# A change to a kernel

A Trainium2 kernel in raw Bass. Each change is traced through the code before it is run; then its result is given, and at the end why.

## The inputs

The reference program's inputs, by name, type and shape:

~~~text
L0_attn_x: float32 [4, 1024, 256]
L0_attn_wq: float32 [256, 256]
L0_attn_bq: float32 [256]
L0_attn_wk: float32 [256, 256]
L0_attn_bk: float32 [256]
L0_attn_wv: float32 [256, 256]
L0_attn_bv: float32 [256]
L0_attn_wo: float32 [256, 256]
L0_attn_bo: float32 [256]
L0_ffn_wqkv: float32 [2, 256, 1536]
L0_ffn_q_scale: float32 [2, 64]
L0_ffn_k_scale: float32 [2, 64]
L0_ffn_wo: float32 [2, 512, 256]
L0_ffn_ln_g: float32 [2, 256]
L0_ffn_ln_b: float32 [2, 256]
L0_ffn_w1: float32 [2, 256, 1364]
L0_ffn_b1: float32 [2, 1364]
L0_ffn_w2: float32 [2, 682, 256]
L0_ffn_b2: float32 [2, 256]
~~~

## The kernel

This version passes the check below. Parts that the changes do not touch are left out, as marked.

~~~python
import concourse.bass as bass
import itertools
import numpy as np
from concourse import mybir
from contextlib import ExitStack
F32 = mybir.dt.float32
F32R = mybir.dt.float32r
BF16 = mybir.dt.bfloat16
ALU = mybir.AluOpType
ACT = mybir.ActivationFunctionType
AX = mybir.AxisListType
P = 128
B, T, D = 4, 1024, 256
KD = D // P
NT = T // P
CH = 512
NC = T // CH
# ... lines 18 to 27 left out
INNER = H2 * HD2
# ... lines 29 to 43 left out
    def __init__(self, sem, per, credit=0):
        self.sem, self.per, self.credit = sem, per, credit
    def of(self, iteration, item):
        return iteration * self.per + (item + 1 + self.credit)
# ... lines 48 to 59 left out
def prepare(nc, x_all, stacks, ident, neg_half, passed, a):
    with ExitStack() as ctx:
        sb = lambda name, shape, dt=F32: ctx.enter_context(nc.sbuf_tensor(name, shape, dt))
        ps = lambda name, shape: ctx.enter_context(nc.psum_tensor(name, shape, F32))
        sem = lambda name: ctx.enter_context(nc.semaphore(name))
# ... lines 65 to 75 left out
        xn_t = sb("xn_t", [P, KD, T])
# ... lines 77 to 81 left out
        v_ps = [ps(f"v_ps{i}", [P, CH]) for i in range(2)]
        qk_ps = [ps(f"qk_ps{i}", [P, CH]) for i in range(2)]
        weights_in = sem("weights_in")
        x_in = sem("x_in")
# ... lines 86 to 96 left out
        v_copied = Count(sem("v_copied"), NT, 2)
        NI = NC * 2 * KD
# ... lines 99 to 102 left out
        mid_ready = Count(sem("mid_ready"), NI, 2)
# ... lines 104 to 108 left out
        def _(sp):
            def load_x(b):
                if b >= 1:
                    sp.wait_ge(x_in, 16 * b)
                sp.dma_start(x_all[:, b * NT:(b + 1) * NT, :],
                             a["x"][b].rearrange("(t p) d -> p t d", p=P)).then_inc(x_in, 16)
# ... lines 115 to 130 left out
            for b in range(B):
                for t in range(NT):
                    sp.wait_ge(v_copied.sem, v_copied.of(b, t))
# ... lines 134 to 157 left out
        def _(dve):
            dve.sem_inc(xn_ready.sem, xn_ready.credit)
            dve.sem_inc(v_copied.sem, v_copied.credit)
            dve.sem_inc(high_ready.sem, high_ready.credit)
            dve.sem_inc(mid_ready.sem, mid_ready.credit)
# ... lines 163 to 165 left out
            def statistics(b, tiles):
                dve.wait_ge(x_in, b * 16 + 16)
# ... lines 168 to 184 left out
            def copy_v(b, t):
                dve.wait_ge(v_ready.sem, v_ready.of(b, t))
                dve.wait_ge(v_stored[t % 2], b * (16 * NT // 2) + 16 * (t // 2 + 1))
                dve.tensor_tensor(v_out[:, t % 2, :, 0:HD1], v_ps[t % 2][:, 0:D].rearrange("p (h d) -> p h d", h=H1),
                                  b_v[:, :].rearrange("p (h d) -> p h d", h=H1), ALU.add).then_inc(v_copied.sem, 1)
# ... lines 190 to 193 left out
            def mid_low(b, i):
                dve.wait_ge(rest_ready.sem, rest_ready.of(b, i))
                dve.tensor_copy(parts[:, i % 4, 1, :], rest[:, i % 4, :]).then_inc(mid_ready.sem, 1)
                dve.wait_ge(mid_ready.sem, mid_ready.of(b, i))
# ... lines 198 to 232 left out
        def _(pool):
            pool.sem_inc(rest_ready.sem, rest_ready.credit)
            def deviations(b):
                pool.wait_ge(averaged.sem, averaged.of(b, NT - 1))
                wait_apart(pool, passed, moved.sem, moved.of(b, -1))
                pool.tensor_scalar(var_eps[:, :], mean_var[:, :, 1], EPS, None, ALU.add).then_inc(var_ready.sem, 1)
# ... lines 239 to 281 left out
        def _(pe):
# ... lines 283 to 291 left out
            def project_v(b, t):
                pe.wait_ge(xn_t_ready.sem, xn_t_ready.of(b, t))
                pe.wait_ge(v_copied.sem, v_copied.of(b, t - 2))
                for k in range(KD):
                    mm = pe.matmul(v_ps[t % 2][:, 0:D], xn_t[:, k, t * P:(t + 1) * P], w_v[:, k, :],
# ... lines 297 to 350 left out
def causal_attention(nc, x_all, stacks, ident, ident_b, causal, passed, a):
    with ExitStack() as ctx:
        sb = lambda name, shape, dt=F32: ctx.enter_context(nc.sbuf_tensor(name, shape, dt))
        ps = lambda name: ctx.enter_context(nc.psum_tensor(name, [P, CH], F32))
        sem = lambda name: ctx.enter_context(nc.semaphore(name))
# ... lines 356 to 374 left out
        s_ps = [ps(f"s_ps{i}") for i in range(3)]
        o_ps, ot_ps = ps("o_ps"), ps("ot_ps")
        shift_ps = ot_ps
        def count(name, items, credit=0):
            return Count(sem(name), SLOTS * items, credit)
# ... lines 380 to 481 left out
        def _(pe):
# ... lines 483 to 486 left out
            def score_piece(group, i):
                slot, h, (qt, k0, kw) = group[1], i // NP, PIECES[i % NP]
                pe.wait_ge(piece_done.sem, when(piece_done, group, NP * HG, i - 3))
                pe.matmul(s_ps[i % 3][:, 0:kw], q_stack[0:STK, slot, h, qt * P:(qt + 1) * P],
# ... lines 491 to 573 left out
        def _(act):
# ... lines 575 to 589 left out
            def high_parts(l):
# ... lines 591 to 593 left out
                for i in range(4):
                    cols = slice(i * PIECE, (i + 1) * PIECE)
# ... lines 596 to 614 left out
        def _(dve):
            for c in (piece_done, att_ready):
                dve.sem_inc(c.sem, c.credit)
            def reduce_piece(group, i):
# ... lines 619 to 621 left out
                if k0 + kw == (qt + 1) * P:
                    dve.tensor_tensor_reduce(seen[:, i % 3, 0:kw], s_ps[i % 3][:, 0:kw], causal[:, CH - kw:CH], -1.0, BIG,
                                             ALU.add, ALU.min, result).then_inc(piece_done.sem, 1)
                else:
                    dve.tensor_reduce(result, s_ps[i % 3][:, 0:kw], AX.X, ALU.max, negate=True).then_inc(piece_done.sem, 1)
                if (i + 1) % (NP * HALF) == 0:
                    join(group, h // HALF)
            def join(group, half):
                h = slice(half * HALF, (half + 1) * HALF)
# ... lines 631 to 672 left out
        def _(pool):
# ... lines 674 to 681 left out
            def low_parts(l):
                for i in range(4):
                    cols = slice(i * PIECE, (i + 1) * PIECE)
# ... lines 685 to 687 left out
            def group_work(group, previous, following):
                for n in DIAGONAL:
# ... lines 690 to 694 left out
                    if n == DIAGONAL[TC - 1]:
                        for k in range(2):
                            x_tile = x_all[:, bass.ds((group[0] * SLOTS + group[1]) * 2 + k, 1), :]
                            pool.tensor_tensor(x_tile, x_tile, b_o[:, :].unsqueeze(1), ALU.add).then_inc(biased, 1)
# ... lines 699 to 701 left out
def project_causal(nc, x_all, ident, neg_half, passed, a):
    with ExitStack() as ctx:
        sb = lambda name, shape, dt=F32: ctx.enter_context(nc.sbuf_tensor(name, shape, dt))
        ps = lambda name: ctx.enter_context(nc.psum_tensor(name, [P, CH], F32))
        sem = lambda name: ctx.enter_context(nc.semaphore(name))
        count = lambda name, credit=0, per=NT: Count(sem(name), per, credit)
# ... lines 708 to 827 left out
        def _(pool):
            def deviation(b, t):
                wait_apart(pool, passed, averaged.sem, averaged.of(b, t))
                pool.tensor_scalar(var_eps[:, t % 2:t % 2 + 1], mean_var[:, t % 4, 1:2], EPS, None, ALU.add)\
# ... lines 832 to 841 left out
        def _(dve):
            for c in (x1_ready, xn_ready):
                dve.sem_inc(c.sem, c.credit)
            def residual(b, t):
                dve.wait_ge(y_ready.sem, y_ready.of(b, t))
                dve.wait_ge(x1_stored[t % 4], b * (16 * NT // 4) + 16 * (t // 4 + 1))
                dve.wait_ge(xn_ready.sem, xn_ready.of(b, t - 4))
                dve.tensor_tensor(x1[:, t % 4, :].unsqueeze(1), y_ps[t % 2][:, 0:D].unsqueeze(1),
                                  x_all[:, bass.ds(b * NT + t, 1), :], ALU.add).then_inc(x1_ready.sem, 1)
            def statistics(b, t):
                dve.wait_ge(x1_ready.sem, x1_ready.of(b, t))
                dve.bn_stats(stats[:, t % 2, :], x1[:, t % 4, :]).then_inc(counted.sem, 1)
            def average(b, t):
                wait_apart(dve, passed, counted.sem, counted.of(b, t))
                dve.bn_aggr(mean_var[:, t % 4, :], stats[:, t % 2, :]).then_inc(averaged.sem, 1)
            def normalise(b, t):
                dve.wait_ge(rstd_ready.sem, rstd_ready.of(b, t))
                dve.wait_ge(xt_ready.sem, xt_ready.of(b, t - 2))
                dve.tensor_scalar(xn[:, t % 2, :], x1[:, t % 4, :], mean_var[:, t % 4, 0:1], rstd[:, t % 4:t % 4 + 1],
                                  ALU.subtract, ALU.mult).then_inc(xn_ready.sem, 1)
            def step(b, tile):
                for stage, lag in ((residual, 0), (average, 2), (statistics, 1), (normalise, 3)):
                    if tile(lag) is not None:
                        stage(b, tile(lag))
            run(dve, step)
PAIRS = H2 // 2
PW = 2 * WIN
WPC = CH // WIN
UNITS = NT * PAIRS
GROUPS = UNITS // 2
AHEAD = 3
PARTS = ((0, 0), (0, 1), (1, 0))
GS = 3
XR = 2
KR = 4
# ... lines 877 to 882 stand in the diff
    return q // 2 * 2 + h, q % 2
def layers(nc, ident, neg_half, passed, a):
    with ExitStack() as ctx:
        sb = lambda name, shape, dt=F32: ctx.enter_context(nc.sbuf_tensor(name, shape, dt))
        sem = lambda name: ctx.enter_context(nc.semaphore(name))
        count = lambda name, per, credit=0: Count(sem(name), per, credit)
        qkv_ps = ctx.enter_context(nc.psum_tensor("qkv_ps", [P, 3 * CH], F32))
        turn_ps, s0, s1, pt_ps, o_ps = [ctx.enter_context(nc.psum_tensor(n, [P, CH], F32))
                                        for n in ("turn_ps2", "s2_ps0", "s2_ps1", "pt_ps2", "o_ps2")]
        q_ps, v_ps, s_ps = qkv_ps[:, 0:2 * CH], qkv_ps[:, 2 * CH:3 * CH], (s0, s1)
        ln_ps = (qkv_ps[:, 0:CH], qkv_ps[:, CH:2 * CH])
# ... lines 894 to 900 stand in the diff
        w_ffn = sb("w_ffn", [P, 2, WCOLS], F32R)
        w_up = lambda part, k, tile: w_ffn[:, part, (k * UT + tile) * P:(k * UT + tile + 1) * P]
        w_down = lambda part, j, m: w_ffn[:, part, DOWN0 + j * D + m * P:DOWN0 + j * D + (m + 1) * P]
        b_up = sb("b_up", [P, 2, HT])
        b_down = sb("b_down", [P, KD])
        ln_g = sb("ln_g", [P, KD])
        ln_b = sb("ln_b", [P, KD])
        head_scale = sb("head_scale", [P, 4, HD2])
        turn_by = sb("turn_by", [P, NT, 4, HD2])
        band = sb("band", [P, PW])
        x_in = sb("x_in", [P, KD, T + 1])
        x_mid = sb("x_mid", [P, KD, T + 1])
        squares = sb("squares", [P, 2 * INNER])
        inv_norm = sb("inv_norm", [P, 2 * H2])
        sum_sq = sb("sum_sq", [P, 2, 2 * H2])
        qn = sb("qn", [P, 2 * INNER])
        rot_c = sb("rot_c", [P, 2 * INNER])
        rot_s = sb("rot_s", [P, 2 * INNER])
        q_t = sb("q_t", [P, 2, PAIRS, P])
        k_t = sb("k_t", [P, PAIRS, KR * P])
        v_sb = sb("v_tok", [P, VR, INNER])
        raw_w = v_sb[:, :, :].rearrange("p r n -> p (r n)").rearrange("p (k n) -> p k n", k=KD)
        p_sb = sb("p_sb", [P, 4, 2, PW])
        negmax = sb("negmax2", [P, 4, 2])
        total = sb("total", [P, 2, PAIRS, 2])
        inv_total = sb("inv_total", [P, 2, PAIRS, 2])
        inv_wide = sb("inv_wide", [P, H2, HD2])
        p_t = sb("p_t", [P, 4, 2, 2, P])
        o_t = sb("o_t", [P, PAIRS, CH])
# ... lines 930 to 945 left out
        x_loaded = sem("x_loaded")
        w_high = count("wq_high", 3 * KD)
        w_low = count("wq_low", 3 * KD)
        x_high = count("x_high", NT)
        x_low = count("x_low", NT)
        tables_in = sem("tables_in")
        pads = sem("pads")
        scaled_tables = count("scaled_tables", 1, 1)
        q_ready = count("q_ready", NT)
        v_ready = count("v_ready2", NT, 1)
        squared = count("squared", NT, 1)
        v_copied = count("v_copied2", NT, 1)
        summed = count("summed2", NT)
        clamped = count("clamped", NT, 1)
        inv_ready = count("inv_ready", NT)
        qn_ready = count("qn_ready", NT, 1)
        cos_ready = count("cos_ready", NT, 1)
        sin_ready = count("sin_ready", 4 * NT, 4)
        rot_ready = count("rot_ready", NT, 2)
        turned = count("turned2", 2 * NT, 4)
        turn_copied = count("turn_copied", 2 * NT, 1)
        s_ready = count("s_ready2", UNITS, 8)
        s_masked = count("s_masked", 2 * UNITS, 4)
        exp_done = count("exp_done2", 2 * UNITS)
        inv_sum = count("inv_sum", NT, 2)
        widened = count("widened", NT)
        spread = count("spread", NT)
        o_scaled = count("o_scaled", NT)
        pt_ready = count("pt_ready", UNITS, 4)
# ... lines 975 to 982 stand in the diff
        var_ready = count("var_ready2", NC)
        rstd_ready = count("rstd_ready2", NC)
        hn_ready = count("hn_ready", NT)
        back_ready = count("back_ready", NC * KD, 1)
        hn_t_ready = count("hn_t_ready", NC * KD, 1)
        hn_t_split = count("hn_t_split", NC * KD, 1)
        up_ready = count("up_ready", NC * HT)
        gelu_done = count("gelu_done", NC * HT)
        hidden_ready = count("hidden_ready", NC * HT, 2)
        hidden_high = count("hidden_high", NC * HT)
        hidden_split = count("hidden_split", NC * HT, GS)
        down_ready = count("down_ready", NC * KD)
        out_ready = count("out_ready", NC * KD, 2)
        out_stored = [sem(f"out_stored{k}") for k in range(KD)]
        x1_in = sem("x1_in")
        fin_turned = count("fin_turned", 2 * NC)
        fin_added = count("fin_added", 2 * NC)
        fin_stored = sem("fin_stored")
        block = ctx.enter_context(nc.Block())
        @block.sync
        def _(sp):
            def load_qkv_weights(l):
                dmas = [(raw_w, a["wqkv"][l].rearrange("(k p) n -> p k n", p=P))]
                half = HD2 // 2
                for j, name in ((0, "q_scale"), (2, "k_scale")):
                    dmas += [(head_scale[:, j, :], a[name][l].partition_broadcast(P)),
                             (head_scale[:, j + 1, 0:half], a[name][l, half:HD2].partition_broadcast(P)),
                             (head_scale[:, j + 1, half:HD2], a[name][l, 0:half].partition_broadcast(P))]
                for dst, src in dmas:
                    sp.dma_start(dst, src).then_inc(qkv_weights_in, 16)
                return 16 * len(dmas)
            def load_ffn_weights(l):
                dmas = [(w_out[:, :, :], a["wo2"][l].rearrange("(k p) n -> p k n", p=P))]
# ... lines 1016 to 1025 left out
            def load_x(it):
# ... lines 1027 to 1029 left out
                for k in range(KD):
                    sp.dma_start(x_in[:, k, k:k + T], a["xt_scratch"][it % B, k]).then_inc(x_loaded, 16)
# ... lines 1032 to 1039 left out
                sp.dma_start(a["out"][it % B, c * CH:(c + 1) * CH, :].rearrange("(t p) d -> p t d", p=P),
                             fin[:, :, :]).then_inc(fin_stored, 16)
            for s in out_stored:
                sp.sem_inc(s, 16)
            def load_tables():
                sp.dma_start(turn_by[:, :, :, :].rearrange("p t j d -> p t (j d)"),
                             a["rotary"].rearrange("(t p) j d -> p t (j d)", p=P)).then_inc(tables_in, 16)
            load_x(0)
            per_layer = load_qkv_weights(0)
            load_tables()
            sp.wait_ge(x_loaded, 16 * KD)
            sp.wait_ge(qkv_weights_in, per_layer)
            sp.sem_inc(qkv_go.sem, 1)
            sp.wait_ge(tables_in, 16)
            sp.sem_inc(tables_go.sem, 1)
            per_layer_ffn = load_ffn_weights(0)
            for it in range(DEPTH * B):
                layer_ends = it == B - 1
                if it % B == 0:
                    sp.wait_ge(ffn_weights_in, per_layer_ffn * (it // B + 1))
                    sp.wait_ge(parts_in, 32 * (it // B + 1))
                sp.sem_inc(ffn_go.sem, 1)
                if it > B:
                    store_fin(it - 1, 1)
                if it >= B:
                    load_x1(it, 0)
                if layer_ends:
                    sp.wait_ge(pv_done.sem, pv_done.of(it, GROUPS - 1))
                    load_qkv_weights(1)
                if it < LAST:
# ... lines 1070 to 1076 stand in the diff
                        sp.wait_ge(qkv_weights_in, 2 * per_layer)
                    sp.sem_inc(qkv_go.sem, 1)
                    if layer_ends:
                        sp.wait_ge(tables_in, 32)
                        sp.sem_inc(tables_go.sem, 1)
                if it < B:
                    for c in range(NC):
                        for k in range(KD):
                            sp.wait_ge(out_ready.sem, out_ready.of(it, c * KD + k))
                            sp.dma_start(a["xt_scratch"][it, k, :, c * CH:(c + 1) * CH],
                                         x_mid[:, k, k + c * CH:k + (c + 1) * CH])\
                                .then_inc(out_stored[k], 16)
                else:
                    store_fin(it, 0)
                    load_x1(it, 1)
                if layer_ends:
                    load_ffn_weights(1)
            store_fin(LAST, 1)
            sp.wait_ge(fin_stored, 16 * NC * B)
            for s in out_stored:
                sp.wait_ge(s, 16 * (NC * B + 1))
        @block.tensor
        def _(pe):
            for c in (v_ready, turned, s_ready, pt_ready, pv_done, wo_ready, back_ready):
                pe.sem_inc(c.sem, c.credit)
            pe.wait_ge(pads, 3)
            def project(it, w, part):
                if w == 0 and part == 0:
                    pe.wait_ge(hn_t_ready.sem, hn_t_ready.of(it, -1))
                if w == 0 and it % B == 0:
# ... lines 1107 to 1111 left out
                else:
                    pe.wait_ge(v_copied.sem, v_copied.of(it, w - 1))
                steps = [(k, wp, xp) for k in range(KD) for wp, xp in PARTS]
                for n, (k, wp, xp) in enumerate(steps):
                    mm = pe.matmul(qkv_ps[:, part * CH:(part + 1) * CH], x_parts[:, w % XR, xp, k, :],
                                   w_qkv[:, wp, k, part * INNER:(part + 1) * INNER], start=n == 0,
# ... lines 1118 to 1122 left out
            def final_tiles(it, c, j, bank):
                pe.wait_ge(out_ready.sem, out_ready.of(it, (c + 1) * KD - 1))
                for t in range(2):
                    for k in range(KD):
                        at = k + c * CH + (2 * j + t) * P
                        mm = pe.transpose(bank[:, (t * KD + k) * P:(t * KD + k + 1) * P], x_mid[:, k, at:at + P],
                                          ident[:, :])
                mm.then_inc(fin_turned.sem, 1)
            def turn(it, w, j):
                if it > B and w == 2 and j == 0:
                    pe.wait_ge(fin_added.sem, fin_added.of(it - 1 - B, 3))
                if w >= 3 and j == 0:
                    pe.wait_ge(o_scaled.sem, o_scaled.of(it, w - 3))
                pe.wait_ge(rot_ready.sem, rot_ready.of(it, w))
                pe.wait_ge(turn_copied.sem, turn_copied.of(it, 2 * w + j - 1))
                for p in range(PAIRS):
                    mm = pe.transpose(turn_ps[:, p * P:(p + 1) * P],
                                      rot_c[:, j * INNER + p * P:j * INNER + (p + 1) * P], ident[:, :])
                mm.then_inc(turned.sem, 1)
            def scores(it, g):
                w = 2 * g // PAIRS
                pe.wait_ge(turn_copied.sem, turn_copied.of(it, 2 * w + 1))
                pe.wait_ge(s_masked.sem, s_masked.of(it, 4 * g - 1))
                if g == 0:
                    pe.wait_ge(hidden_ready.sem, hidden_ready.of(it, -2))
                first, last = max(0, w - 1), w
                if first % KR < last % KR:
                    runs = [(first, last + 1)]
                else:
                    runs = [(t, t + 1) for t in range(first, last + 1)]
                for h, (t0, t1) in itertools.product(range(2), runs):
                    for u in (2 * g, 2 * g + 1):
                        p, side = place(u, h)
                        r = slice(side * HD2, (side + 1) * HD2)
                        to = (h + 1) * PW - (w + 1 - t0) * P
                        mm = pe.matmul(s_ps[side][:, to:to + (t1 - t0) * P], q_t[r, w % 2, p, :],
# ... lines 1159 to 1177 stand in the diff
                    for k in range(KD):
                        mm = pe.transpose(ln_ps[t // 2][:, (t % 2) * D + k * P:(t % 2) * D + (k + 1) * P],
                                          x_mid[:, k, c * CH + t * P:c * CH + (t + 1) * P], ident[:, :])
                    if t % 2:
                        mm.then_inc(ln_ready.sem, 1)
            def features_first(it, c):
                pe.wait_ge(hn_ready.sem, hn_ready.of(it, (c + 1) * TC - 1))
                for k in range(KD):
                    for t in range(TC):
                        mm = pe.transpose(ln_ps[k][:, t * P:(t + 1) * P], hn[:, t, k * P:(k + 1) * P],
                                          ident[:, :])
                    mm.then_inc(back_ready.sem, 1)
            def up(it, c, j):
                i = c * HT + j
                pe.wait_ge(hn_t_split.sem, hn_t_split.of(it, (c + 1) * KD - 1))
                if i == 0:
# ... lines 1194 to 1200 stand in the diff
                    pe.wait_ge(out_ready.sem, out_ready.of(it, KD - 1))
                elif i > 1:
                    pe.wait_ge(hidden_ready.sem, hidden_ready.of(it, i - 2))
                outs = [(0, j, P), (1, HT - 1 + j, P)] if j < HT - 1 else [(0, UT - 1, GL + HL)]
                for bank, tile, rows in outs:
                    steps = [(k, w, h) for k in range(KD) for w, h in PARTS]
                    for n, (k, w, h) in enumerate(steps):
                        mm = pe.matmul(up_pair(c, j)[bank][0:rows, :], w_up(w, k, tile)[:, 0:rows], hn_t[:, h, k, :],
                                       start=n == 0, stop=n == len(steps) - 1)
                mm.then_inc(up_ready.sem, 1)
            def attention(it):
                def turn_probs(u):
                    w = u // PAIRS
                    pe.wait_ge(exp_done.sem, exp_done.of(it, 2 * u + 1))
                    pe.wait_ge(pt_copied.sem, pt_copied.of(it, u - 1))
                    if u == 0:
                        pe.wait_ge(out_ready.sem, out_ready.of(it, -1))
                    for h in range(2):
                        for kt in range(0 if w else 1, 2):
                            mm = pe.transpose(pt_ps[:, (h * 2 + kt) * P:(h * 2 + kt + 1) * P],
                                              p_sb[:, u % 4, h, kt * P:(kt + 1) * P], ident[:, :])
                    mm.then_inc(pt_ready.sem, 1)
                def spread_sums(w):
                    pe.wait_ge(widened.sem, widened.of(it, w))
                    pe.wait_ge(turn_copied.sem, turn_copied.of(it, 2 * min(w + 2, NT - 1) + 1))
                    for p in range(PAIRS):
                        mm = pe.transpose(turn_ps[:, p * P:(p + 1) * P], inv_wide[:, 2 * p:2 * p + 2, :], ident[:, :])
                    mm.then_inc(spread.sem, 1)
                def values(g):
# ... lines 1230 to 1233 left out
                    pe.wait_ge(v_copied.sem, v_copied.of(it, w))
# ... lines 1235 to 1237 left out
                        for kt in range(0 if w else 1, 2):
                            for u in (2 * g, 2 * g + 1):
                                p, side = place(u, h)
                                head = 2 * p + side
                                mm = pe.matmul(o_ps[side * HD2:(side + 1) * HD2, p * P:(p + 1) * P],
                                               v_sb[:, (w - 1 + kt) % VR, head * HD2:(head + 1) * HD2],
                                               p_t[:, u % 4, h, kt, :], start=kt == (0 if w else 1), stop=kt == 1,
                                               tile_position=(0, side * HD2))
                    mm.then_inc(pv_done.sem, 1)
                for u in range(UNITS + 3):
                    w, p = u // PAIRS, u % PAIRS
                    if EARLY <= u < UNITS and u % 2 == 0:
                        scores(it, u // 2)
                    if 2 <= u < UNITS + 2:
                        turn_probs(u - 2)
                    if p < 2 and w + 1 < NT:
                        turn(it, w + 1, p)
                    if it > B and u == 1:
                        final_tiles(it - 1, 1, 0, o_ps)
                    if it > B and u == 2:
                        pe.wait_ge(turn_copied.sem, turn_copied.of(it, 3))
                        final_tiles(it - 1, 1, 1, turn_ps)
                    if u >= PAIRS + 2 and (u - 2) % PAIRS == 0:
                        spread_sums((u - 2) // PAIRS - 1)
                    if p >= 1 and w + AHEAD < NT:
                        project(it, w + AHEAD, p - 1)
                    if OUT_AT <= u < OUT_AT + KD:
                        project_out(it, 0, u - OUT_AT)
                    if u == NORM_AT:
# ... lines 1267 to 1272 stand in the diff
                def down(c, m):
                    pe.wait_ge(hidden_split.sem, hidden_split.of(it, (c + 1) * HT - 2))
                    steps = [(j, w, h) for j in range(HT) for w, h in PARTS]
                    for n, (j, w, h) in enumerate(steps):
                        rows = P if j < HT - 1 else HL
                        if n == (HT - 1) * len(PARTS):
                            pe.wait_ge(hidden_split.sem, hidden_split.of(it, (c + 1) * HT - 1))
                        mm = pe.matmul(down_bank(c, m)[:, :], w_down(w, j, m)[0:rows], hidden[0:rows, h, j, :],
                                       start=n == 0, stop=n == len(steps) - 1)
                    mm.then_inc(down_ready.sem, 1)
                def project_next(w):
                    if more:
                        for part in range(3):
                            project(it + 1, w, part)
                def turn_next(j):
                    if more:
# ... lines 1289 to 1296 stand in the diff
                    up(it, 0, j)
                features_first(it, 1)
                down(0, 0)
                project_next(0)
                down(0, 1)
                up(it, 1, 0)
                up(it, 1, 1)
                if it >= B:
                    pe.wait_ge(turn_copied.sem, turn_copied.of(it, 2 * NT - 1))
                    final_tiles(it, 0, 0, turn_ps)
                project_next(1)
                turn_next(0)
                up(it, 1, 2)
                turn_next(1)
                up(it, 1, 3)
                up(it, 1, 4)
                if it >= B:
                    if more:
                        pe.wait_ge(turn_copied.sem, turn_copied.of(it + 1, 1))
                    else:
                        pe.wait_ge(fin_added.sem, fin_added.of(it - B, 0))
                    final_tiles(it, 0, 1, turn_ps)
                up(it, 1, 5)
                project_next(2)
                if more:
                    scores(it + 1, 0)
                down(1, 0)
                down(1, 1)
                if not more:
                    for j in range(2):
                        final_tiles(it, 1, j, ln_ps[j])
# ... lines 1328 to 1340 left out
        def _(act):
            for c in (squared, v_copied, turn_copied, pt_copied, o_copied, hn_t_ready):
# ... lines 1343 to 1348 left out
            def high_weights(l):
                act.wait_ge(qkv_go.sem, qkv_go.of(l * B, 0))
                for part in range(3):
                    for k in range(KD):
                        cols = slice(part * INNER, (part + 1) * INNER)
                        act.copy(w_qkv[:, 0, k, cols], raw_w[:, k, cols]).then_inc(w_high.sem, 1)
            def high_x(it, w):
# ... lines 1356 to 1359 left out
                act.copy(x_parts[:, w % XR, 0], x_in[:, :, w * P:(w + 1) * P]).then_inc(x_high.sem, 1)
            def copy_v(it, w):
# ... lines 1362 to 1366 left out
                act.copy(v_sb[:, w % VR, :], v_ps).then_inc(v_copied.sem, 1)
# ... lines 1368 to 1382 left out
            def scale_norm(it, c):
                act.wait_ge(back_ready.sem, back_ready.of(it, (c + 1) * KD - 1))
                for k in range(KD):
                    for out in (full_t(k), hn_t[:, 0, k, :]):
                        ins = act.activation(out, ln_ps[k], ACT.Identity, bias=ln_b[:, k:k + 1], scale=ln_g[:, k:k + 1])
                    ins.then_inc(hn_t_ready.sem, 1)
            def attention(it):
# ... lines 1390 to 1402 left out
                def copy_output(w):
                    act.wait_ge(pv_done.sem, pv_done.of(it, (w + 1) * PAIRS // 2 - 1))
                    if w % WPC == 0:
                        act.wait_ge(wo_ready.sem, wo_ready.of(it, w // WPC * KD - 1))
                    act.copy(o_t[:, :, w % WPC * P:(w % WPC + 1) * P], o_ps[:, :].rearrange("p (h t) -> p h t", h=PAIRS))\
                       .then_inc(o_copied.sem, 1)
                for u in range(UNITS + 3):
                    w, p = u // PAIRS, u % PAIRS
                    if 2 <= u < UNITS + 2:
                        copy_probs(u - 2)
                    if EARLY <= u < UNITS:
# ... lines 1414 to 1494 left out
        def _(pool):
            for c in (scaled_tables, clamped, cos_ready, rot_ready):
                pool.sem_inc(c.sem, c.credit)
            pool.memset(x_in[:, 1, 0:1], 0.0).then_inc(pads, 1)
            pool.memset(x_mid[:, 1, 0:1], 0.0).then_inc(pads, 1)
# ... lines 1500 to 1517 left out
            def rotate(it, w):
                pool.wait_ge(qn_ready.sem, qn_ready.of(it, w))
                pool.wait_ge(turned.sem, turned.of(it, 2 * w - 1))
                heads = lambda t, j: t[:, j * INNER:(j + 1) * INNER].rearrange("p (h d) -> p h d", h=H2)
# ... lines 1522 to 1527 left out
                pool.tensor_tensor(rot_c[:, :], rot_c[:, :], rot_s[:, :], ALU.add).then_inc(rot_ready.sem, 1)
            def deviations(it, c):
                t = slice(c * TC, (c + 1) * TC)
                wait_apart(pool, passed, averaged.sem, averaged.of(it, (c + 1) * TC - 1))
                pool.tensor_scalar(var_eps[:, t], mean_var[:, t, 1], EPS, None, ALU.add).then_inc(var_ready.sem, 1)
# ... lines 1533 to 1570 left out
        def _(dve):
            for c in (qn_ready, sin_ready, s_masked, inv_sum, mid_ready, hn_t_split, hidden_ready, hidden_split, out_ready):
# ... lines 1573 to 1575 left out
            def low_weights(l):
                for part in range(3):
                    for k in range(KD):
                        cols = slice(part * INNER, (part + 1) * INNER)
# ... lines 1580 to 1582 left out
            def low_x(it, w):
                dve.wait_ge(x_high.sem, x_high.of(it, w))
                dve.tensor_tensor(x_parts[:, w % XR, 1], x_in[:, :, w * P:(w + 1) * P],
                                  as_float(x_parts[:, w % XR, 0]), ALU.subtract).then_inc(x_low.sem, 1)
            def sums(it, w):
                dve.wait_ge(squared.sem, squared.of(it, w))
                dve.wait_ge(clamped.sem, clamped.of(it, w - 1))
                dve.tensor_reduce(sum_sq[:, 0, :], heads(squares[:, :]), AX.X, ALU.add).then_inc(summed.sem, 1)
            def unit_vectors(it, w):
                dve.wait_ge(inv_ready.sem, inv_ready.of(it, w))
                dve.wait_ge(cos_ready.sem, cos_ready.of(it, w - 1))
                dve.wait_ge(sin_ready.sem, sin_ready.of(it, 4 * w - 1))
                dve.tensor_tensor(heads(qn[:, :]), heads(q_ps), inv_norm[:, :].unsqueeze(2)
                                  .to_broadcast([P, 2 * H2, HD2]), ALU.mult).then_inc(qn_ready.sem, 1)
            def times_sin(it, w):
                if w == 0:
                    dve.wait_ge(scaled_tables.sem, scaled_tables.of(it // B, 0))
                dve.wait_ge(qn_ready.sem, qn_ready.of(it, w))
                dve.wait_ge(rot_ready.sem, rot_ready.of(it, w - 1))
                half = HD2 // 2
                for j in range(2):
                    src = heads(qn[:, j * INNER:(j + 1) * INNER])
                    dst = heads(rot_s[:, j * INNER:(j + 1) * INNER])
                    for to in range(2):
                        o, i = slice(to * half, (to + 1) * half), slice((1 - to) * half, (2 - to) * half)
                        dve.tensor_tensor(dst[:, :, o], src[:, :, i], turn_by[:, w, 2 * j + 1, o].unsqueeze(1)
                                          .to_broadcast([P, H2, half]), ALU.mult).then_inc(sin_ready.sem, 1)
            def mask_scores(it, u):
                k0 = 0 if u // PAIRS else WIN
                for h in range(2):
                    if h == 0:
                        wait_apart(dve, passed, s_ready.sem, s_ready.of(it, u))
                        wait_apart(dve, passed, pt_ready.sem, pt_ready.of(it, u - 4))
# ... lines 1616 to 1628 stand in the diff
                for t in tiles:
                    dve.wait_ge(ln_ready.sem, ln_ready.of(it, t // 2))
                    dve.bn_stats(stats[:, t, :], tile(t)).then_inc(counted.sem, 1)
                if half:
                    wait_apart(dve, passed, counted.sem, counted.of(it, (c + 1) * TC - 1))
                    for t in range(c * TC, (c + 1) * TC):
                        dve.bn_aggr(mean_var[:, t, :], stats[:, t, :]).then_inc(averaged.sem, 1)
            def normalise(it, c, half):
                dve.wait_ge(averaged.sem, averaged.of(it, (c + 1) * TC - 1))
                dve.wait_ge(rstd_ready.sem, rstd_ready.of(it, c))
                dve.wait_ge(hn_t_split.sem, hn_t_split.of(it, c * KD - 1))
                for t in range(c * TC + 2 * half, c * TC + 2 * half + 2):
                    dve.tensor_scalar(hn[:, t % TC, :], tile(t), mean_var[:, t, 0:1], rstd[:, t:t + 1],
                                      ALU.subtract, ALU.mult).then_inc(hn_ready.sem, 1)
            def split_norm(it, c):
                for k in range(KD):
                    dve.wait_ge(hn_t_ready.sem, hn_t_ready.of(it, c * KD + k))
                    dve.tensor_tensor(hn_t[:, 1, k, :], full_t(k), as_float(hn_t[:, 0, k, :]), ALU.subtract)\
                       .then_inc(hn_t_split.sem, 1)
            def final_add(it, c, j, bank):
                dve.wait_ge(fin_turned.sem, fin_turned.of(it - B, 2 * c + j))
                dve.wait_ge(x1_in, 16 * ((it - B) * NC + c + 1))
                tiles = fin[:, 2 * j:2 * j + 2, :]
                dve.tensor_tensor(tiles, bank[:, :].rearrange("p (t d) -> p t d", t=2), tiles, ALU.add)\
                   .then_inc(fin_added.sem, 1)
            def attention(it):
                def invert_sums(w):
                    dve.wait_ge(exp_done.sem, exp_done.of(it, 2 * (w + 1) * PAIRS - 1))
                    if w >= 2:
                        dve.wait_ge(widened.sem, widened.of(it, w - 2))
                    dve.reciprocal(inv_total[:, w % 2], total[:, w % 2]).then_inc(inv_sum.sem, 1)
                def scale_output(w):
                    dve.wait_ge(spread.sem, spread.of(it, w))
                    dve.wait_ge(o_copied.sem, o_copied.of(it, w))
                    window = o_t[:, :, w % WPC * P:(w % WPC + 1) * P]
                    dve.tensor_tensor(window, turn_ps[:, :].rearrange("p (h t) -> p h t", h=PAIRS), window, ALU.mult)\
                       .then_inc(o_scaled.sem, 1)
                for u in range(UNITS + 4):
                    w, p = u // PAIRS, u % PAIRS
                    if p == 2 and w + AHEAD + 1 < NT:
                        low_x(it, w + AHEAD + 1)
                    if p == 3 and w + AHEAD < NT:
                        sums(it, w + AHEAD)
                    if EARLY <= u < UNITS:
                        mask_scores(it, u)
                    if u >= PAIRS + 1 and (u - 1) % PAIRS == 0:
                        invert_sums((u - 1) // PAIRS - 1)
                    if u >= PAIRS + 3 and (u - 3) % PAIRS == 0:
                        scale_output((u - 3) // PAIRS - 1)
                    if it > B and u in (1, 3):
                        final_add(it - 1, 1, u // 2, turn_ps if u // 2 else o_ps)
                    if p == 0 and w + 2 < NT:
                        unit_vectors(it, w + 2)
                    if p == 1 and w + 2 < NT:
                        times_sin(it, w + 2)
                    if OUT_AT < u <= OUT_AT + KD:
                        residual(it, 0, u - OUT_AT - 1)
                    if u in (NORM_AT + 1, NORM_AT + 2):
# ... lines 1687 to 1692 stand in the diff
                    rows = P if j < HT - 1 else HL
                    dve.wait_ge(gelu_done.sem, gelu_done.of(it, c * HT + j))
                    slot = gate[0:rows, (c * HT + j) % GS, :]
                    dve.scalar_tensor_tensor(out=slot, in0=up_pair(c, j)[0][0:rows, :], scalar=b_up[0:rows, 0, j:j + 1],
                                             in1=slot, op0=ALU.add, op1=ALU.mult).then_inc(hidden_ready.sem, 1)
                def low(c, j):
                    rows = P if j < HT - 1 else HL
                    dve.wait_ge(hidden_high.sem, hidden_high.of(it, c * HT + j))
                    dve.tensor_tensor(hidden[0:rows, 1, j, :], gate[0:rows, (c * HT + j) % GS, :],
                                      as_float(hidden[0:rows, 0, j, :]), ALU.subtract).then_inc(hidden_split.sem, 1)
                def output(c, m):
                    dve.wait_ge(down_ready.sem, down_ready.of(it, c * KD + m))
# ... lines 1705 to 1712 stand in the diff
                    gated(0, j)
                    if j == 0:
                        statistics(it, 1, 0)
                        statistics(it, 1, 1)
                    if j == 2:
                        normalise(it, 1, 0)
                        normalise(it, 1, 1)
                    if more and j == 5:
                        if it == B - 1:
                            low_weights(1)
                        for w in range(XR):
                            low_x(it + 1, w)
                low(0, HT - 1)
                split_norm(it, 1)
                output(0, 0)
                if more:
                    sums(it + 1, 0)
                output(0, 1)
                if more:
                    unit_vectors(it + 1, 0)
                for j in range(HT):
                    if j:
                        low(1, j - 1)
                    gated(1, j)
                    if it >= B and j in (1, 4):
                        final_add(it, 0, j // 4, turn_ps)
                    if more and j == 0:
                        times_sin(it + 1, 0)
                    if more and j in (1, 3):
# ... lines 1742 to 1756 left out
                if not more:
                    for j in range(2):
                        final_add(it, 1, j, ln_ps[j])
# ... lines 1760 to 1776 left out
def build(nc, a):
    with ExitStack() as ctx:
# ... lines 1779 to 1800 left out
        with nc.sbuf_tensor("x_all", [P, B * NT, D], F32) as x_all:
            with ExitStack() as inner:
                stacks = [inner.enter_context(nc.sbuf_tensor(name, [P, SLOTS, HG, T], BF16))
# ... lines 1804 to 1810 left out
def rotary_tables():
# ... lines 1812 to 1814 left out
    t = np.arange(T, dtype=f)
    angle = t[:, None] * inv_freq[None, :]
    base = ((half + f(0.4 * HD2)) / f(1.4 * HD2)).astype(f)
    power = ((t - f(T // 2)) / f(WIN // 2)).astype(f)
# ... lines 1819 to 1828 left out
def kernel(**inputs):
# ... lines 1830 to 1837 left out
    scratch = {"v_scratch": ([B * NG, P, NT, HG * VW], F32), "qk_scratch": ([2, B * NG, 3, GF, T], BF16),
               "att_scratch": ([B * NG, T, GF], F32), "x1_scratch": ([B, T, D], F32), "xt_scratch": ([B, KD, P, T], F32),
# ... lines 1840 to 1842 left out
    a["out"] = nc.dram_tensor("out", [B, T, D], F32, kind="ExternalOutput").ap()
# ... lines 1844 to 1846 left out
~~~

## The check

Each version is built for the chip and then run in the instruction-level simulator with its race detector on. The run must end, and the outputs must be finite and agree with the reference within bounds. A version can fail by a data race, a semaphore race, a deadlock, NaN or inf, wrong values, a read of memory that it has not written, or a refusal by the build. The simulator fills memory that was never written with NaN and refuses most reads of bytes that still belong to an earlier tile.

## Change 1, to the kernel above

~~~diff
--- before.py
+++ after.py
@@ -877,6 +877,8 @@
 EARLY = 2
 VR = 6
 OUT_AT, NORM_AT = 5 * PAIRS + 1, 6 * PAIRS
+OUT_RUNS = ((0, CH), (CH, T - P), (T - P, T))
+RUNS = len(OUT_RUNS)
 LAST = DEPTH * B - 1
 def place(u, h):
     q = u % PAIRS
@@ -894,7 +896,7 @@
         pair = ((s0, s1), (pt_ps, o_ps))
         up_pair = lambda c, j: pair[(c + j + 1) % 2]
         down_bank = lambda c, m: pair[1][m if c == 0 else 1 - m]
-        out_bank = lambda c, m: ln_ps[m] if c == 0 else s_ps[m]
+        out_bank = lambda r, m: (ln_ps[m], s_ps[m][:, 0:CH - P], v_ps[:, m * P:(m + 1) * P])[r]
         w_qkv = sb("w_qkv", [P, 2, KD, 3 * INNER], F32R)
         x_parts = sb("x_parts", [P, XR, 2, KD, P], F32R)
         w_out = sb("w_out", [P, INNER // P, D])
@@ -975,8 +977,8 @@
         pt_copied = count("pt_copied", UNITS, 1)
         pv_done = count("pv_done2", GROUPS, 2)
         o_copied = count("o_copied2", NT, 1)
-        wo_ready = count("wo_ready", NC * KD, 4)
-        mid_ready = count("mid_ready2", NC * KD, 4)
+        wo_ready = count("wo_ready", RUNS * KD, 4)
+        mid_ready = count("mid_ready2", RUNS * KD, 4)
         ln_ready = count("ln_ready", NC * 2)
         counted = count("counted2", NT)
         averaged = count("averaged2", NT)
@@ -1070,7 +1072,7 @@
                     if layer_ends:
                         sp.wait_ge(rot_ready.sem, rot_ready.of(it, NT - 1))
                         load_tables()
-                    sp.wait_ge(mid_ready.sem, mid_ready.of(it, NC * KD - 1))
+                    sp.wait_ge(mid_ready.sem, mid_ready.of(it, RUNS * KD - 1))
                     load_x(it + 1)
                     sp.wait_ge(x_loaded, 16 * KD * (it + 2))
                     if layer_ends:
@@ -1159,19 +1161,22 @@
                                        k_t[r, p, t0 % KR * P:(t0 % KR + t1 - t0) * P], start=True, stop=True)
                         if h and t1 == w + 1:
                             mm.then_inc(s_ready.sem, 1)
-            def project_out(it, c, m):
-                if c == 0 and m == 0:
+            def project_out(it, r, m):
+                t0, t1 = OUT_RUNS[r]
+                if r == 0 and m == 0:
                     pe.wait_ge(ffn_go.sem, ffn_go.of(it, 0))
                     pe.wait_ge(qn_ready.sem, qn_ready.of(it, NT - 1))
-                if c == 1 and m == 0:
+                if r == 1 and m == 0:
                     pe.wait_ge(s_masked.sem, s_masked.of(it, 2 * UNITS - 1))
-                pe.wait_ge(o_scaled.sem, o_scaled.of(it, (c + 1) * WPC - 1))
+                if r == 2 and m == 0:
+                    pe.wait_ge(v_copied.sem, v_copied.of(it, NT - 1))
+                pe.wait_ge(o_scaled.sem, o_scaled.of(it, t1 // P - 1))
                 for k in range(INNER // P):
-                    mm = pe.matmul(out_bank(c, m)[:, :], w_out[:, k, m * P:(m + 1) * P],
-                                   o_t[:, k, :], start=k == 0, stop=k == INNER // P - 1)
+                    mm = pe.matmul(out_bank(r, m), w_out[:, k, m * P:(m + 1) * P],
+                                   o_t[:, k, t0 % CH:t0 % CH + t1 - t0], start=k == 0, stop=k == INNER // P - 1)
                 mm.then_inc(wo_ready.sem, 1)
             def tokens_first(it, c):
-                pe.wait_ge(mid_ready.sem, mid_ready.of(it, (c + 1) * KD - 1))
+                pe.wait_ge(mid_ready.sem, mid_ready.of(it, (RUNS if c else 1) * KD - 1))
                 if c == 1:
                     pe.wait_ge(hn_t_ready.sem, hn_t_ready.of(it, KD - 1))
                 for t in range(TC):
@@ -1194,7 +1199,7 @@
                     pe.wait_ge(pt_copied.sem, pt_copied.of(it, UNITS - 1))
                     pe.wait_ge(o_copied.sem, o_copied.of(it, NT - 1))
                 elif i == 1:
-                    pe.wait_ge(mid_ready.sem, mid_ready.of(it, NC * KD - 1))
+                    pe.wait_ge(mid_ready.sem, mid_ready.of(it, RUNS * KD - 1))
                 elif i == HT:
                     pe.wait_ge(hidden_ready.sem, hidden_ready.of(it, i - 1))
                 elif i == HT + 1:
@@ -1267,6 +1272,8 @@
                         tokens_first(it, 0)
                     if u == NORM_AT + 5:
                         features_first(it, 0)
+                    if u == UNITS + 1:
+                        project_out(it, 1, 0)
                     if u >= 4 and u % 2 == 0:
                         values((u - 4) // 2)
             def feed_forward(it, more):
@@ -1289,8 +1296,9 @@
                         if it >= B and j == 0:
                             pe.wait_ge(fin_added.sem, fin_added.of(it - B, 0))
                         turn(it + 1, 0, j)
-                project_out(it, 1, 0)
                 project_out(it, 1, 1)
+                project_out(it, 2, 0)
+                project_out(it, 2, 1)
                 up(it, 0, 0)
                 tokens_first(it, 1)
                 for j in range(1, HT):
@@ -1616,13 +1624,14 @@
                     dve.tensor_tensor_reduce(p_sb[:, u % 4, h, k0:PW], s_ps[u % 2][:, h * PW + k0:(h + 1) * PW],
                                              band[:, k0:PW], 1.0, BIG, ALU.add, ALU.min,
                                              negmax[:, u % 4, h:h + 1]).then_inc(s_masked.sem, 1)
-            def residual(it, c, m):
-                dve.wait_ge(wo_ready.sem, wo_ready.of(it, c * KD + m))
-                if c == 0 and m == 0 and it <= B:
+            def residual(it, r, m):
+                t0, t1 = OUT_RUNS[r]
+                dve.wait_ge(wo_ready.sem, wo_ready.of(it, r * KD + (m if r < RUNS - 1 else KD - 1)))
+                if r == 0 and m == 0 and it <= B:
                     for stored in out_stored:
                         dve.wait_ge(stored, it * (16 * NC) + 16)
-                s = slice(m + c * CH, m + (c + 1) * CH)
-                dve.tensor_tensor(x_mid[:, m, s], out_bank(c, m)[:, :], x_in[:, m, s], ALU.add).then_inc(mid_ready.sem, 1)
+                s = slice(m + t0, m + t1)
+                dve.tensor_tensor(x_mid[:, m, s], out_bank(r, m), x_in[:, m, s], ALU.add).then_inc(mid_ready.sem, 1)
             tile = lambda t: ln_ps[t % TC // 2][:, (t % 2) * D:(t % 2 + 1) * D]
             def statistics(it, c, half):
                 tiles = range(c * TC + 2 * half, c * TC + 2 * half + 2)
@@ -1687,6 +1696,7 @@
                         statistics(it, 0, u - NORM_AT - 1)
                     if u in (NORM_AT + 3, NORM_AT + 4):
                         normalise(it, 0, u - NORM_AT - 3)
+                residual(it, 1, 0)
                 split_norm(it, 0)
             def feed_forward(it, more):
                 def gated(c, j):
@@ -1705,8 +1715,9 @@
                     s = slice(m + c * CH, m + (c + 1) * CH)
                     dve.scalar_tensor_tensor(out=x_mid[:, m, s], in0=down_bank(c, m)[:, :], scalar=b_down[:, m:m + 1],
                                              in1=x_mid[:, m, s], op0=ALU.add, op1=ALU.add).then_inc(out_ready.sem, 1)
-                residual(it, 1, 0)
                 residual(it, 1, 1)
+                residual(it, 2, 0)
+                residual(it, 2, 1)
                 for j in range(HT):
                     if j:
                         low(0, j - 1)
~~~

### Trace

1. The diff, in order.
 - New `OUT_RUNS` = (0,512), (512,896), (896,1024); `RUNS` = 3.
 - `out_bank` is indexed by run: `ln_ps[m]`, `s_ps[m][:, 0:384]`, `v_ps[:, m*128:(m+1)*128]`.
 - `wo_ready` and `mid_ready` go from 4 to 6 items per iteration, credit 4 kept.
 - SP: the wait before `load_x(it + 1)` becomes item 5.
 - PE: `project_out` works by run; `tokens_first` waits for item 1 or 5; `up` at i == 1 waits for item 5.
 - PE: `project_out(it, 1, 0)` moves into the attention loop at u == 33; (1,1), (2,0), (2,1) start the feed-forward.
 - DVE: `residual` works by run; (1,0) comes before `split_norm(it, 0)`, the rest after it.

2. Sizes. `3 * CH` columns for three `INNER` parts, and `raw_w` and `o_ps` indexing, give INNER = 512, PAIRS = 4, UNITS = 32, WPC = 4. `OUT_AT` = 21, `NORM_AT` = 24. Run 0 reads `o_t` 0:512, run 1 reads 0:384 (windows 4, 5, 6), run 2 reads 384:512 (window 7). Outputs are 512, 384 and 128 columns, each matching its moving operand and within one bank. The residual slices are m+t0 to m+t1, of equal width, and end at 1025 for m = 1, the width of `x_in` and `x_mid`. Shapes agree.

3. Counts. `of(it, n)` = 6·it + n + 5. PE increments `wo_ready` in order (0,0), (0,1), (1,0), (1,1), (2,0), (2,1), and DVE increments `mid_ready` in the same order, six each. The credit is added once by `sem_inc(c.sem, c.credit)`. `copy_output` keeps `wo_ready.of(it, w // WPC * KD - 1)`: w = 0 asks for item -1, which is 4 at it = 0 and all six reads of the former iteration at it = 1 (10). w = 4 asks for item 1, both reads of run 0. That formula uses KD only and stays right with six items.

4. Could `project_out(it, 1, 0)` at u = 33 wait for something PE issues later? It asks `o_scaled` item 6. `scale_output(6)` runs at DVE u = 31 and needs `spread` 6 and `o_copied` 6. `spread_sums(6)` is PE u = 30. `copy_output(6)` needs `pv_done` 13, which is `values(13)`, PE u = 30. Widening needs `invert_sums(6)`, DVE u = 29, after `exp_done` 55. The last score group is `scores(15)` at PE u = 30, so `s_masked` 63 comes at DVE u = 31, ahead of `scale_output(6)` in that trip. `turn_probs(31)` is issued at u = 33 before the projection. Nothing depends on PE u = 34. No cycle.

5. The new place of `residual(it, 1, 0)` on DVE: the loop runs to u = 35, where `scale_output(7)` waits for `spread_sums(7)` and `values(15)`, both PE u = 34, after the moved projection. Neither needs this residual. `wo_ready` item 2 then comes. `split_norm(it, 0)` follows, and PE's `up(it, 0, 0)` waits on its output; but the projections (1,1), (2,0), (2,1) precede `up`, wanting only `o_scaled` 7 and `v_copied` 7. DVE's three later residuals therefore find their increments. This direction closes too.

6. Does the early projection touch `o_t` while window 7 is being written? `copy_output(7)` and `scale_output(7)` write columns 384:512; run 1 reads 0:384. Disjoint bytes. Run 2 waits `o_scaled.of(it, 7)`. The next iteration's window 0 write waits for all six reads, from step 3.

7. Bank s0 and s1. Last readers in attention are the masks; `r == 1 and m == 0` waits for `s_masked` item 63, which is both halves of unit 31 and so all earlier ones on DVE. PE then writes s0, later s1 with the wait already made. DVE reads s0 after item 2, s1 after item 3, so a PE write to s1 beside a read of s0 is a different bank. The next writer is `up(it, 0, 1)`, on pair[0] = (s0, s1), waiting `mid_ready` item 5. `up(it, 0, 0)` uses `pt_ps` and `o_ps`. Closed.

8. Bank `v_ps`, the third bank of `qkv_ps`. Two groups share it: m = 0 at columns 0:128, m = 1 at 128:256. The Trainium skill on PSUM says a group's first matmul clears the written bits of the whole bank, not the data. Group 0 has issued its stop matmul before group 1 starts, and matmuls complete in program order, so its sums stay. Could DVE read m = 0 while PE writes m = 1, a collision? The wait is `r * KD + (m if r < RUNS - 1 else KD - 1)`: for r = 2 that is item 5 for both m. The read starts after both groups. That line closes it.

9. Who used `v_ps` before? The last `project(it, 7, 2)` falls in w = 4 of the loop, u = 17 to 19. ACT copies it in `copy_v`, and `r == 2` waits `v_copied.of(it, 7)`. Afterwards `project(it+1, 0, 2)` writes it in `project_next(0)`, behind `tokens_first(it, 1)`, which waits for `mid_ready` item 5 on PE. Both DVE reads are then over. The transposes of `tokens_first` go to banks 0 and 1.

10. `x_mid` is written earlier in time by (1,0): columns 512:896, k = 0. At it ≤ B the stores of the former iteration are waited in `residual(it, 0, 0)`, 32·it + 16 on both semaphores, covering both chunks. For it > B, `final_tiles(it - 1, 1, 0/1)` reads chunk 1 at PE u = 1 and 2, well before the matmul that gives item 2. `tokens_first(it, 0)` reads k = 0 at 0:512 and k = 1 at 0:512; (1,0) writes k = 0 from 512 up. No overlap, so its wait on item 1 suffices. For c = 1, k = 1 it reads 512:1024, all written by item 5.

11. `x_in` is read through 1025 by run 2; `load_x(it + 1)` waits for item 5. The weights `w_out` are already in place at run 0 through `ffn_go`; their reload follows `out_ready` waits on SP at it = 3, past every projection of that iteration.

12. New operands: DVE adds one PSUM input and one SBUF input into SBUF, fp32, starting at partition 0; PE writes fp32 PSUM. All legal. Left-out lines could hold another use of the old item count; the printed lines show none.

13. Weighing. The riskiest new access is DVE reading `v_ps` columns 0:128 beside PE's second group in the same bank, closed by the item 5 wait; next is the reuse of `v_ps` by the following projection, closed by `tokens_first`'s wait. No cycle or stale count was found. The forecast is a pass, with the unprinted waits as the remaining doubt.

Verdict before the run: it passes the check (chance of passing: 90 in 100).

### Result

The version passed the check. It also gave the right result on a Trainium2 chip.

## Why change 1 passed

A near version failed with a data race:

~~~text
PsumBankConflict: PSUM bank conflict (core 0): DVE READ(qkv_ps) and the earlier PE WRITE(qkv_ps) both use PSUM bank 2, partitions 0-31, and nothing orders them: the earlier instruction is PE instruction #3440 and engine DVE is only synchronized with PE instructions through #3436.
Prior Instruction I-13054 :  PE Matmult out=[dt.float32@qkv_ps_set+1152:[[1536, 128], [1, 128]]] in=[dt.float32@o_t_set+1920:[[2048, 128], [1, 128]], dt.float32@w_out_set+896:[[1024, 128], [1, 128]]] start_tensor_calc=False stop_tensor_calc=True tile_size=(128, 128) tile_position=(0, 0)  update:S[wo_ready]++1
[cut]
~~~

From that version to this one:

~~~diff
--- before.py
+++ after.py
@@ -1627,5 +1627,5 @@
             def residual(it, r, m):
                 t0, t1 = OUT_RUNS[r]
-                dve.wait_ge(wo_ready.sem, wo_ready.of(it, r * KD + m))
+                dve.wait_ge(wo_ready.sem, wo_ready.of(it, r * KD + (m if r < RUNS - 1 else KD - 1)))
                 if r == 0 and m == 0 and it <= B:
                     for stored in out_stored:
~~~

Run 2 puts both output halves into one PSUM bank: `out_bank` gives `v_ps[:, m * P:(m + 1) * P]`, and PE issues `project_out(it, 2, 0)` and `project_out(it, 2, 1)` back to back. The columns are disjoint but the bank is shared. The Trainium skill's PSUM page states that two engines must not access the same bank and quadrant at once, whatever the address.

The line that keeps DVE out is `wo_ready.of(it, r * KD + (m if r < RUNS - 1 else KD - 1))`. For r = 2 it asks for item 5 for both halves, so both groups have finished before either read. Runs 0 and 1 give each half its own bank, so waiting for item r * KD + m is enough there.

The near version waited `r * KD + m`, item 4 for m = 0. Its message names a DVE read of `qkv_ps`, bank 2, against PE #3440. The output offset 1152 is 1024 + 128, which is run 2, m = 1; the weight offset 896 is k = 3, m = 1. DVE was ordered only through #3436, four matmuls earlier, likely the end of group m = 0. The reading instruction is not printed; it is likely `residual(it, 2, 0)`. The near version on a chip: not run. The rule stands in both the skill page and the message.

The trace in hindsight. The forecast was right, and step 8 decided it: it asked whether DVE reads m = 0 while PE writes m = 1 and closed this with the item 5 wait.

Step 9 is false in one place: "The last `project(it, 7, 2)` falls in w = 4 of the loop, u = 17 to 19". The call is `project(it, w + AHEAD, p - 1)`, so part 2 needs p = 3 and is issued at u = 19 only; u = 17 and 18 are parts 0 and 1. The conclusion stands.

Step 4 rests on left-out lines for where `copy_output(6)` and the widening are issued, and step 9 on the body of `copy_v`. The passing run settles the doubt about a hang or race there in the simulator.

To carry over. When a change places two matmul groups in column halves of one PSUM bank on the same partitions, with no PE wait for the read between them, and another engine reads the first half, check that its wait covers both groups, not only the group it reads.
